# A change to a kernel

A Trainium2 kernel in raw Bass. Each change is traced through the code before it is run; then its result is given, and at the end why.

## The inputs

The reference program's inputs, by name, type and shape:

~~~text
dense_ctx: float32 [512, 16]
ids: int32 [512, 32]
tbl_0: float32 [1250, 32]
tbl_1: float32 [12500, 32]
tbl_2: float32 [125000, 32]
tbl_3: float32 [12500, 32]
tbl_4: float32 [125000, 32]
tbl_5: float32 [12500, 32]
tbl_6: float32 [12500, 32]
tbl_7: float32 [1000, 32]
tbl_8: float32 [1000, 32]
tbl_9: float32 [12500, 32]
tbl_10: float32 [1000, 32]
tbl_11: float32 [125000, 32]
tbl_12: float32 [125000, 32]
tbl_13: float32 [12500, 32]
tbl_14: float32 [125000, 32]
tbl_15: float32 [125000, 32]
tbl_16: float32 [1000, 32]
tbl_17: float32 [1000, 32]
tbl_18: float32 [12500, 32]
tbl_19: float32 [1000, 32]
tbl_20: float32 [125000, 32]
tbl_21: float32 [1250, 32]
tbl_22: float32 [1000, 32]
tbl_23: float32 [1000, 32]
tbl_24: float32 [1250, 32]
tbl_25: float32 [1250, 32]
tbl_26: float32 [1250, 32]
tbl_27: float32 [1250, 32]
tbl_28: float32 [1000, 32]
tbl_29: float32 [1250, 32]
tbl_30: float32 [1250, 32]
tbl_31: float32 [1000, 32]
W_top1: float32 [272, 512]
b_top1: float32 [512]
W_top2: float32 [512, 256]
b_top2: float32 [256]
W_top3: float32 [256, 1]
L0_rec_filter_0: float32 [1, 1024, 128]
L0_rec_filter_1: float32 [1, 4096, 128]
~~~

## The kernel

This version passes the check below. Lines that stand in the diff are not repeated here, as marked.

~~~python
from contextlib import ExitStack
import numpy as np
import concourse.bass as bass
from concourse import mybir
BATCH, FIELDS, DIM, MAPS = 512, 32, 32, 128
DENSE, HID1, HID2 = 16, 512, 256
P = 128
TILES = BATCH // P
D_GROUP = 4
GROUPS_TILE = DIM // D_GROUP
GROUPS = TILES * GROUPS_TILE
CHUNKS = GROUPS * D_GROUP
SHIFTS = FIELDS // 2
TAIL = FIELDS // 2
KQ = SHIFTS * FIELDS // P
# ... lines 16 to 23 stand in the diff
ACT_N, DVE_N = D_GROUP * ACT_C, D_GROUP * DVE_C
ACT_RING, DVE_RING, PROD_RING = 2, 4, 2 * ACT_C
# ... lines 26 to 42 stand in the diff
        def sb(name, shape, dt=f32):
            return ctx.enter_context(nc.sbuf_tensor("sb_" + name, shape, dt))
        def sem(name):
            return ctx.enter_context(nc.semaphore(name))
        ids_sb = sb("ids", [P, TILES, FIELDS], i32)
        ids_next = sb("ids_next", [P, FIELDS], i32)
        rows_next = sb("rows_next", [P, FIELDS, DIM])
# ... lines 50 to 61 stand in the diff
        w0t_b = sb("w0t_b", [P, MAPS])
        w0t_hi = sb("w0t_hi", [P, MAPS], f32r)
        w0t_r = sb("w0t_r", [P, MAPS], f32r)
        ident = sb("ident", [P, P])
        ident_r = sb("ident_r", [P, P], f32r)
        c1_hi = sb("c1_hi", [P, 2, D_GROUP * P], f32r)
        c1_lo = sb("c1_lo", [P, 2, D_GROUP * P], f32r)
        w1_raw = sb("w1_raw", [P, FIELDS, MAPS])
        w1_hi = sb("w1_hi", [P, FIELDS * MAPS], f32r)
        w1_lo = sb("w1_lo", [P, FIELDS * MAPS], f32r)
        prod = sb("prod", [P, PROD_RING, BANK])
        gpair = sb("gpair", [P, 2 * BANK])
        gsum = sb("gsum", [P, D_GROUP, BANK])
        gfold = sb("gfold", [P, D_GROUP, BANK // 2])
        acc = sb("acc", [P, 2, D_GROUP, 2 * MAPS])
        c2 = sb("c2", [P, D_GROUP, MAPS])
        s1 = sb("s1", [P, TILES, D_GROUP * P])
        s2 = sb("s2", [P, TILES, D_GROUP * MAPS])
        wt1 = sb("wt1", [P, 2, HID1])
        wt1_d = sb("wt1_d", [DENSE, HID1])
        wt2 = sb("wt2", [P, HID1 // P, HID2])
        wt3 = sb("wt3", [P, HID2 // P])
        bt1 = sb("bt1", [P, HID1 // P])
        bt2 = sb("bt2", [P, HID2 // P])
        dense_sb = sb("dense", [P, TILES, DENSE])
        dense_t = sb("dense_t", [DENSE, BATCH])
        f1 = sb("f1", [P, BATCH])
        f2b = sb("f2b", [P, TILES, MAPS])
        f2 = sb("f2", [P, BATCH])
        s_half = sb("s_half", [P, 2, TILES, 2 * P])
        h1 = sb("h1", [P, HID1 // P, BATCH])
        h2 = sb("h2", [P, HID2 // P, BATCH])
        y_sb = sb("y", [1, BATCH])
        banks = [ctx.enter_context(nc.psum_tensor(f"bank{i}", [P, BANK], f32)) for i in range(8)]
# ... lines 96 to 115 stand in the diff
            sp.dma_start(ids_sb[:, :, :], ids.rearrange("(t p) f -> p t f", p=P)).then_inc(ids_in, 16)
            sp.dma_start(w1_raw[:, :, :], w1.rearrange("(h m) n -> m h n", m=MAPS)).then_inc(w1_in, 16)
            sp.dma_start(wt1[:, :, :], w_top1[0:2 * P, :].rearrange("(k p) n -> p k n", p=P)).then_inc(mlp_in, 16)
            sp.dma_start(wt1_d[:, :], w_top1[2 * P:2 * P + DENSE, :]).then_inc(mlp_in, 16)
            sp.dma_start(wt2[:, :, :], w_top2.rearrange("(k p) n -> p k n", p=P)).then_inc(mlp_in, 16)
            sp.dma_start(wt3[:, :], w_top3.rearrange("(k p) o -> p (k o)", p=P),
                         allow_slow_non_contiguous=True).then_inc(mlp_in, 16)
            sp.dma_start(bt1[:, :], b_top1.rearrange("(k p) -> p k", p=P),
                         allow_slow_non_contiguous=True).then_inc(mlp_in, 16)
# ... lines 125 to 130 stand in the diff
        @block.gpsimd
        def _(pool):
            def wait(semaphore, value):
                if not isinstance(value, int) or value > 0:
                    pool.wait_ge(semaphore, value)
            def settle():
                pool.sem_inc(settled, 1)
            def gather(src_ids, f):
                nc.gpsimd.indirect_dma_start(
                    out=rows_next[:, f, :], out_offset=None, in_=tables[f],
                    in_offset=bass.IndirectOffsetOnAxis(ap=src_ids, axis=0)).then_inc(gathered[f // F_BLOCK], 16)
            def switch_tile(t):
                for block_sem in gathered:
                    pool.wait_ge(block_sem, 16 * F_BLOCK * (t + 1))
                pool.wait_ge(xs_ready, GROUPS_TILE * t)
                pool.wait_ge(row_steps, ROW_STEPS * GROUPS_TILE * t)
                settle()
                nc.gpsimd.tensor_copy(emb[:, :, :], rows_next[:, :, :].rearrange("p f d -> p d f")).then_inc(emb_ready, 1)
                pool.wait_ge(emb_ready, t)
# ... lines 150 to 170 stand in the diff
            def add_products(g, c):
                wait(sums, SUM_N * g + 2 * c)
                if c == 0:
                    wait(folded, g)
                pool.wait_ge(products, ACT_N * g + ACT_C * (c + 1))
                both = prod[:, (c % 2) * ACT_C:(c % 2 + 1) * ACT_C, :].rearrange("p k n -> p (k n)")
                nc.gpsimd.tensor_tensor(out=gpair[:, :], in0=both[:, 0:2 * BANK], in1=both[:, 2 * BANK:4 * BANK],
                                        op=ALU.add).then_inc(sums, 1)
                pool.wait_ge(sums, SUM_N * g + 2 * c + 1)
                nc.gpsimd.tensor_tensor(out=gsum[:, c, :], in0=gpair[:, 0:BANK], in1=gpair[:, BANK:2 * BANK],
                                        op=ALU.add).then_inc(sums, 1)
            def fold(g):
                pool.wait_ge(sums, SUM_N * (g + 1))
                wait(final_steps, 3 * g)
                nc.gpsimd.tensor_tensor(out=gfold[:, :, :], in0=gsum[:, :, 0:BANK // 2], in1=gsum[:, :, BANK // 2:BANK],
                                        op=ALU.add).then_inc(folded, 1)
            nc.gpsimd.memset(ident[:, :], 0.0).then_inc(ident_steps, 1)
            pool.wait_ge(ident_steps, 1)
            nc.gpsimd.affine_select(out=ident[:, :], in_=ident[:, :], compare_op=ALU.not_equal, fill=1.0, base=0,
                                    pattern=[[-1, P]], channel_multiplier=1).then_inc(ident_steps, 1)
            pool.wait_ge(ids_in, 16)
            for f in range(FIELDS):
                gather(ids_sb[:, 0, f:f + 1], f)
            pool.wait_ge(emb_first, BLOCKS)
            stage_rows(0, 0, 0)
            stage_scalars(0, 0)
            stage_rows(1, 1, D_GROUP)
            def batch_tile(t, last):
                for j in range(GROUPS_TILE):
                    g = GROUPS_TILE * t + j
                    for c in range(D_GROUP):
                        q = D_GROUP * j + c
                        if not last:
                            if q == 0:
# ... lines 205 to 222 stand in the diff
            batch_tile(0, False)
            with pool.Fori(1, TILES - 1) as t:
                batch_tile(t, False)
# ... lines 226 to 256 stand in the diff
                    hi, lo = (x[:, parity, c * P:(c + 1) * P] for x in (c1_hi, c1_lo))
# ... lines 258 to 266 stand in the diff
                            k = ACT_C * c + ACT_BANKS.index(hq)
                            if not (first and k < ACT_RING):
                                pe.wait_ge(products, ACT_N * g + k + 1 - ACT_RING)
                            bank, full = ps_act[k % ACT_RING], act_full
                        else:
                            k = DVE_C * c + DVE_BANKS.index(hq)
                            if not (first and k < DVE_RING):
                                pe.wait_ge(stt_done, STT_N * g + H_BANK * (k + 1 - DVE_RING))
                            bank, full = ps_dve[k % DVE_RING], dve_full
                        cols = slice(hq * BANK, (hq + 1) * BANK)
                        nc.tensor.matmul(bank[:, :], hi, w1_hi[:, cols], start=True, stop=False)
                        nc.tensor.matmul(bank[:, :], hi, w1_lo[:, cols], start=False, stop=False)
                        nc.tensor.matmul(bank[:, :], lo, w1_hi[:, cols], start=False, stop=True).then_inc(full, 1)
            def turn_features(tiles):
                part = mlp_part(tiles)
                if part == 0:
                    pe.wait_ge(mlp_in, 16 * MLP_DMAS)
                else:
                    pe.wait_ge(h2_ready, HID2 // P)
                for i, t in enumerate(range(tiles.start, tiles.stop)):
                    last = nc.tensor.transpose(ps_turn[0:DENSE, i * P:(i + 1) * P], dense_sb[:, t, :], ident[:, :])
                last.then_inc(mlp_turned, 1)
                pe.wait_ge(mlp_fold, 4 * (part + 1))
                for i, t in enumerate(range(tiles.start, tiles.stop)):
                    last = nc.tensor.transpose(ps_c1[:, i * P:(i + 1) * P], f2b[:, t, :], ident[:, :])
                last.then_inc(mlp_turned, 1)
            def mlp(tiles):
                part, cols = mlp_part(tiles), slice(tiles.start * P, tiles.stop * P)
                n = cols.stop - cols.start
                pe.wait_ge(mlp_copied, 2 * (part + 1))
                for m in range(HID1 // P):
                    if m == 2:
                        pe.wait_ge(products, ACT_N * GROUPS)
                    if m == 2 and part:
                        pe.wait_ge(y_ready, part)
                    maps, bank = slice(m * P, (m + 1) * P), banks[m]
                    nc.tensor.matmul(bank[:, 0:n], wt1[:, 0, maps], f1[:, cols], start=True, stop=False)
                    nc.tensor.matmul(bank[:, 0:n], wt1[:, 1, maps], f2[:, cols], start=False, stop=False)
                    nc.tensor.matmul(bank[:, 0:n], wt1_d[:, maps], dense_t[:, cols], start=False, stop=True).then_inc(h1_full, 1)
                for m in range(HID2 // P):
                    for k in range(HID1 // P):
                        if m == 0:
                            pe.wait_ge(h1_ready, HID1 // P * part + max(k, 1) + 1)
                        last = nc.tensor.matmul(banks[m][:, 0:n], wt2[:, k, m * P:(m + 1) * P], h1[:, k, cols],
                                                start=k == 0, stop=k == HID1 // P - 1)
                    last.then_inc(h2_full, 1)
                for k in range(HID2 // P):
                    pe.wait_ge(h2_ready, HID2 // P * part + k + 1)
                    last = nc.tensor.matmul(banks[2][0:1, 0:n], wt3[:, k:k + 1], h2[:, k, cols], start=k == 0, stop=k == HID2 // P - 1)
# ... lines 316 to 365 stand in the diff
                            continue
                        i = ACT_BANKS.index(hq)
                        k = ACT_C * c + i
                        if i == 0 and (c >= 2 or not first):
                            act.wait_ge(sums, SUM_N * g + 2 * (c - 2) + 1)
                        act.wait_ge(act_full, ACT_N * g + k + 1)
                        for j in range(H_BANK):
                            h = hq * H_BANK + j
                            cols = slice(j * MAPS, (j + 1) * MAPS)
                            last_product = nc.scalar.activation(prod[:, k % PROD_RING, cols], ps_act[k % ACT_RING][:, cols],
                                                                ACT.Copy, scale=xs[:, parity, c, h:h + 1])
                        last_product.then_inc(products, 1)
            def copy_features(tiles):
                part, cols = mlp_part(tiles), slice(tiles.start * P, tiles.stop * P)
                n = cols.stop - cols.start
                act.wait_ge(mlp_turned, 2 * part + 1)
# ... lines 382 to 394 stand in the diff
                part, cols = mlp_part(tiles), slice(tiles.start * P, tiles.stop * P)
                n = cols.stop - cols.start
                if part:
                    copy_features(tiles)
                for m in range(HID1 // P):
                    act.wait_ge(h1_full, HID1 // P * part + m + 1)
                    nc.scalar.activation(h1[:, m, cols], banks[m][:, 0:n], ACT.Relu, bias=bt1[:, m:m + 1]).then_inc(h1_ready, 1)
                for m in range(HID2 // P):
                    act.wait_ge(h2_full, HID2 // P * part + m + 1)
                    nc.scalar.activation(h2[:, m, cols], banks[m][:, 0:n], ACT.Relu, bias=bt2[:, m:m + 1]).then_inc(h2_ready, 1)
                act.wait_ge(y_full, part + 1)
# ... lines 406 to 419 stand in the diff
            dve.wait_ge(w0_steps, 2)
            nc.vector.tensor_tensor(out=w0m[:, :, :], in0=w0m[:, :, :], in1=w0m_b[:, :, :], op=ALU.add)
# ... lines 422 to 429 stand in the diff
            for i in range(BLOCKS):
                fields = slice(i * F_BLOCK, (i + 1) * F_BLOCK)
                dve.wait_ge(gathered[i], 16 * F_BLOCK)
# ... lines 433 to 442 stand in the diff
                nc.vector.scalar_tensor_tensor(out=c1_lo[:, parity, :], in0=ps_c1[:, :], scalar=0.0,
                                               in1=c1_hi[:, parity, :].bitcast(f32), op0=ALU.max,
                                               op1=ALU.subtract).then_inc(lo_ready, 1)
                dve.wait_ge(c1_free, n)
                nc.vector.scalar_tensor_tensor(out=s1[:, tile, :], in0=ps_c1[:, :], scalar=0.0, in1=s1[:, tile, :],
                                               op0=ALU.max, op1=ALU.add).then_inc(c1_free, 1)
            def finish(n, parity, tile, step):
                if step == 0:
                    dve.wait_ge(folded, n + 1)
                    nc.vector.tensor_tensor(out=acc[:, parity, :, :], in0=acc[:, parity, :, :], in1=gfold[:, :, :],
                                            op=ALU.add).then_inc(final_steps, 1)
                elif step == 1:
                    dve.wait_ge(final_steps, 3 * n + 1)
                    nc.vector.tensor_tensor(out=c2[:, :, :], in0=acc[:, parity, :, 0:MAPS],
                                            in1=acc[:, parity, :, MAPS:2 * MAPS], op=ALU.add).then_inc(final_steps, 1)
                else:
                    dve.wait_ge(final_steps, 3 * n + 2)
                    nc.vector.scalar_tensor_tensor(out=s2[:, tile, :], in0=c2[:, :, :].rearrange("p d n -> p (d n)"),
                                                   scalar=0.0, in1=s2[:, tile, :], op0=ALU.max,
                                                   op1=ALU.add).then_inc(final_steps, 1)
            def group(g, parity, tile_next, tile_before, first=False, last=False):
                dve.wait_ge(xs_ready, g + 1)
                for c in range(D_GROUP):
                    if c == D_GROUP - 1 and not first:
# ... lines 467 to 474 stand in the diff
                            fold_features(EARLY)
                        if hq in ACT_BANKS:
                            continue
                        k = DVE_C * c + DVE_BANKS.index(hq)
                        if c == 1 and not first and k > DVE_C:
                            finish(g - 1, 1 - parity, tile_before, k - DVE_C - 1)
                        dve.wait_ge(dve_full, DVE_N * g + k + 1)
                        bank = ps_dve[k % DVE_RING]
                        for j in range(H_BANK):
                            h = hq * H_BANK + j
                            half = acc[:, parity, c, (i % 2) * MAPS:(i % 2 + 1) * MAPS]
                            source = bank[:, j * MAPS:(j + 1) * MAPS]
                            x_h = xs[:, parity, c, h:h + 1]
                            if i < 2:
                                ins = nc.vector.tensor_scalar(half, source, x_h, None, ALU.mult)
                            else:
                                dve.wait_ge(stt_done, STT_N * g + H_BANK * k + j - 1)
                                ins = nc.vector.scalar_tensor_tensor(out=half, in0=source, scalar=x_h, in1=half,
                                                                     op0=ALU.mult, op1=ALU.add)
                            ins.then_inc(stt_done, 1)
                            i += 1
            def fold_features(tiles):
                part = mlp_part(tiles)
                f1_t = f1[:, :].rearrange("p (t b) -> p t b", t=TILES)
                for m, (src, dst) in enumerate(((s2, f2b[:, tiles, :]), (s1, f1_t[:, tiles, :]))):
                    nc.vector.tensor_tensor(out=s_half[:, m, tiles, :], in0=src[:, tiles, 0:2 * P],
                                            in1=src[:, tiles, 2 * P:4 * P], op=ALU.add).then_inc(mlp_fold, 1)
                    dve.wait_ge(mlp_fold, 4 * part + 2 * m + 1)
                    nc.vector.tensor_tensor(out=dst, in0=s_half[:, m, tiles, 0:P], in1=s_half[:, m, tiles, P:2 * P],
                                            op=ALU.add).then_inc(mlp_fold, 1)
            dve.wait_ge(sums_zeroed, 2)
            for kq in range(KQ):
                make_pairs(0, kq)
            low_part(0, 0, 0)
            group(0, 0, 0, 0, first=True)
            with dve.Fori(0, (GROUPS - 2) // 2) as i:
                group(2 * i + 1, 1, (i + 1) // 4, i // 4)
                group(2 * i + 2, 0, (2 * i + 3) // 8, (2 * i + 1) // 8)
            group(GROUPS - 1, 1, None, TILES - 1, last=True)
            dve.wait_ge(stt_done, STT_N * GROUPS)
            for step in range(3):
                finish(GROUPS - 1, 1, TILES - 1, step)
            dve.wait_ge(final_steps, 3 * GROUPS)
            fold_features(LATE)
def kernel(**inputs):
    import concourse.bacc as bacc
    from concourse.bass_utils import run_bass_kernel_spmd
    nc = bacc.Bacc("TRN2", target_bir_lowering=False, num_devices=1)
    h, k = np.arange(FIELDS)[None, :], np.arange(SHIFTS + 1)[:, None]
# ... lines 524 to 546 stand in the diff
~~~

## The check

Each version is built for the chip and then run in the instruction-level simulator with its race detector on. The run must end, and the outputs must be finite and agree with the reference within bounds. A version can fail by a data race, a semaphore race, a deadlock, NaN or inf, wrong values, a read of memory that it has not written, or a refusal by the build. The simulator fills memory that was never written with NaN and refuses most reads of bytes that still belong to an earlier tile.

## Change 1, to the kernel above

~~~diff
--- before.py
+++ after.py
@@ -16,8 +16,7 @@
 BANK = 512
 H_BANK = BANK // MAPS
 HQ = FIELDS // H_BANK
-LOW_ROW = 3 * FIELDS
-TAIL_ROW = 2 * FIELDS
+TAIL_ROWS = 4 * TAIL
 ACT_BANKS = (0, 2, 4, 6)
 DVE_BANKS = tuple(hq for hq in range(HQ) if hq not in ACT_BANKS)
 ACT_C, DVE_C = len(ACT_BANKS), len(DVE_BANKS)
@@ -26,17 +25,20 @@
 STT_N = DVE_N * H_BANK
 SUM_N = 2 * D_GROUP
 assert ACT_C == 4 and ACT_N % ACT_RING == 0 and DVE_N % DVE_RING == 0 and ACT_N % PROD_RING == 0
-TURN_AT = {(0, 0): 0, (0, 3): 1, (0, 6): 2, (1, 3): 3, (1, 7): 4, (2, 3): 5}
-USES = 2 + KQ
+TURN_AT = (2, 7)
+EVACUATE_AT = (3, 0)
+PAIRS_AT = {(0, 3): 0, (0, 5): 1, (0, 7): 2, (1, 3): 3}
+LOADS = 2 * (P // FIELDS)
 L1_AT = {(1, 1): 0, (1, 5): 1, (2, 1): 2, (2, 5): 3, (2, 7): 4}
 HIGH_AT, LOW_AT = (3, 0), (3, 1)
 BLOCKS = 4
 F_BLOCK = FIELDS // BLOCKS
+GATHER_CHUNKS = 22
 EARLY = slice(0, TILES - 1)
 LATE = slice(TILES - 1, TILES)
 def mlp_part(tiles):
     return 0 if tiles == EARLY else 1
-def cin_tower(nc, dense, ids, tables, w_top1, b_top1, w_top2, b_top2, w_top3, w0_a, w0_b, select, w1, out):
+def cin_tower(nc, dense, ids, tables, w_top1, b_top1, w_top2, b_top2, w_top3, w0_a, w0_b, w1, out):
     f32, f32r, i32 = mybir.dt.float32, mybir.dt.float32r, mybir.dt.int32
     ALU, ACT = mybir.AluOpType, mybir.ActivationFunctionType
     with ExitStack() as ctx:
@@ -50,12 +52,12 @@
         emb = sb("emb", [P, DIM, FIELDS])
         xs = sb("xs", [P, 2, D_GROUP, FIELDS])
         tail_raw = sb("tail_raw", [P, D_GROUP, TAIL])
-        rows = sb("rows", [P, 2, D_GROUP, P], f32r)
-        rows_t = sb("rows_t", [P, D_GROUP * P], f32r)
+        tails = sb("tails", [P, 2, D_GROUP * TAIL_ROWS], f32r)
+        tails_t = sb("tails_t", [P, 2 * P], f32r)
+        x_rows = sb("x_rows", [P, 2, P])
+        x_t = sb("x_t", [P, P])
         x_own = sb("x_own", [P, D_GROUP * P])
         pairs = sb("pairs", [P, KQ, D_GROUP * P])
-        select_raw = sb("select_raw", [P, 1 + KQ, P])
-        select_r = sb("select_r", [P, 1 + KQ, P], f32r)
         w0m = sb("w0m", [P, KQ, MAPS])
         w0m_b = sb("w0m_b", [P, KQ, MAPS])
         w0t = sb("w0t", [P, MAPS])
@@ -96,20 +98,22 @@
         ps_turn, ps_c1 = banks[0], banks[1]
         ps_act, ps_dve = banks[2:2 + ACT_RING], banks[2 + ACT_RING:]
         ids_in, w0_in, w1_in, mlp_in = map(sem, ("ids_in", "w0_in", "w1_in", "mlp_in"))
-        w0_zeroed, sums_zeroed, select_in = map(sem, ("w0_zeroed", "sums_zeroed", "select_in"))
+        sums_zeroed = sem("sums_zeroed")
         ids_staged, emb_first, emb_ready, settled = map(sem, ("ids_staged", "emb_first", "emb_ready", "settled"))
         gathered = [sem(f"gathered_{i}") for i in range(BLOCKS)]
         ident_steps, ident_ready, w0_steps, w1_hi_ready, w1_lo_ready = map(sem, ("ident_steps", "ident_ready", "w0_steps", "w1_hi_ready", "w1_lo_ready"))
-        xs_ready, row_steps, pairs_ready, select_ready = map(sem, ("xs_ready", "row_steps", "pairs_ready", "select_ready"))
+        xs_ready, row_steps, pairs_ready, tail_used = map(sem, ("xs_ready", "row_steps", "pairs_ready", "tail_used"))
         turned, evacuated, l1_done = map(sem, ("turned", "evacuated", "l1_done"))
+        written, spread, sp_settled = map(sem, ("written", "spread", "sp_settled"))
         hi_ready, lo_ready, c1_free = map(sem, ("hi_ready", "lo_ready", "c1_free"))
         act_full, dve_full, products, stt_done = map(sem, ("act_full", "dve_full", "products", "stt_done"))
         sums, folded, final_steps = map(sem, ("sums", "folded", "final_steps"))
         mlp_fold, mlp_turned, mlp_copied = map(sem, ("mlp_fold", "mlp_turned", "mlp_copied"))
         h1_full, h1_ready, h2_full, h2_ready = map(sem, ("h1_full", "h1_ready", "h2_full", "h2_ready"))
         y_full, y_ready, stored = map(sem, ("y_full", "y_ready", "stored"))
-        ROW_STEPS = 5
-        W0_DMAS, MLP_DMAS = 10, 7
+        ROW_STEPS = 4
+        W0_DMAS, MLP_DMAS = 4, 7
+        turned_x = nc.dram_tensor("turned_x", (2, 2 * FIELDS, D_GROUP * P), f32).ap()
         block = ctx.enter_context(nc.Block())
         @block.sync
         def _(sp):
@@ -125,6 +129,34 @@
             sp.dma_start(bt2[:, :], b_top2.rearrange("(k p) -> p k", p=P),
                          allow_slow_non_contiguous=True).then_inc(mlp_in, 16)
             sp.dma_start(dense_sb[:, :, :], dense.rearrange("(t p) f -> p t f", p=P)).then_inc(mlp_in, 16)
+            def spread_rows(n, parity):
+                slot, row = turned_x[parity], D_GROUP * P
+                if not isinstance(n, int) or n >= 2:
+                    sp.wait_ge(spread, 16 * LOADS * (n - 1))
+                    sp.sem_inc(sp_settled, 1)
+                sp.wait_ge(evacuated, 2 * n + 1)
+                sp.sem_inc(sp_settled, 1)
+                for half in range(2):
+                    dst = bass.AP(slot.tensor, slot.offset + half * FIELDS * row, [[P, D_GROUP], [row, FIELDS], [1, P]])
+                    sp.dma_start(dst, x_t[:, :]).then_inc(written, 16)
+                sp.wait_ge(written, 32 * (n + 1))
+                sp.sem_inc(sp_settled, 1)
+                if not isinstance(n, int) or n >= 1:
+                    sp.wait_ge(pairs_ready, KQ * n)
+                    sp.sem_inc(sp_settled, 1)
+                for a in range(P // FIELDS):
+                    sp.dma_start(x_own[a * FIELDS:(a + 1) * FIELDS, :], slot[0:FIELDS, :]).then_inc(spread, 16)
+                if not isinstance(n, int) or n >= 1:
+                    sp.wait_ge(l1_done, n)
+                    sp.sem_inc(sp_settled, 1)
+                for a in range(P // FIELDS):
+                    src = bass.AP(slot.tensor, slot.offset + a * row, [[row, FIELDS], [P // FIELDS * row, KQ], [1, row]])
+                    sp.dma_start(pairs[a * FIELDS:(a + 1) * FIELDS, :, :], src).then_inc(spread, 16)
+            spread_rows(0, 0)
+            spread_rows(1, 1)
+            with sp.Fori(1, GROUPS // 2) as i:
+                spread_rows(2 * i, 0)
+                spread_rows(2 * i + 1, 1)
             sp.wait_ge(y_ready, 2)
             sp.dma_start(out.rearrange("b o -> o b"), y_sb[:, :]).then_inc(stored, 16)
             sp.wait_ge(stored, 16)
@@ -150,21 +182,17 @@
                 settle()
             def stage_rows(n, parity, d0):
                 x = emb[:, d0:d0 + D_GROUP, :]
-                x_hi = rows[:, parity, :, 0:FIELDS]
-                spread = lambda ap: ap.unsqueeze(2).to_broadcast([P, D_GROUP, 2, TAIL])
-                x_a, x_b = spread(x[:, :, 0:TAIL]), spread(x[:, :, TAIL:2 * TAIL])
-                slots = rows[:, parity, :, TAIL_ROW:P].rearrange("p d (a s h) -> p d a s h", a=2, s=2)
+                twice = lambda ap: ap.unsqueeze(2).to_broadcast([P, D_GROUP, 2, TAIL])
+                x_a, x_b = twice(x[:, :, 0:TAIL]), twice(x[:, :, TAIL:2 * TAIL])
+                slots = tails[:, parity, :].rearrange("p (d a s h) -> p d a s h", d=D_GROUP, a=2, s=2)
                 wait(row_steps, ROW_STEPS * n)
                 settle()
-                nc.gpsimd.tensor_copy(x_hi, x).then_inc(row_steps, 1)
+                nc.gpsimd.tensor_copy(x_rows[:, parity, :].rearrange("p (d f) -> p d f", d=D_GROUP), x).then_inc(row_steps, 1)
                 nc.gpsimd.tensor_tensor(out=tail_raw[:, :, :], in0=x[:, :, 0:TAIL], in1=x[:, :, TAIL:2 * TAIL],
                                         op=ALU.mult).then_inc(row_steps, 1)
                 nc.gpsimd.tensor_tensor(out=slots[:, :, :, 0, :], in0=x_a, in1=x_b, op=ALU.mult).then_inc(row_steps, 1)
-                pool.wait_ge(row_steps, ROW_STEPS * n + 1)
-                nc.gpsimd.tensor_tensor(out=rows[:, parity, :, FIELDS:2 * FIELDS], in0=x, in1=x_hi.bitcast(f32),
-                                        op=ALU.subtract).then_inc(row_steps, 1)
                 pool.wait_ge(row_steps, ROW_STEPS * n + 3)
-                nc.gpsimd.tensor_tensor(out=slots[:, :, :, 1, :], in0=spread(tail_raw[:, :, :]),
+                nc.gpsimd.tensor_tensor(out=slots[:, :, :, 1, :], in0=twice(tail_raw[:, :, :]),
                                         in1=slots[:, :, :, 0, :].bitcast(f32), op=ALU.subtract).then_inc(row_steps, 1)
             def stage_scalars(d0, parity):
                 nc.gpsimd.tensor_copy(xs[:, parity, :, :], emb[:, d0:d0 + D_GROUP, 0:FIELDS]).then_inc(xs_ready, 1)
@@ -205,18 +233,18 @@
                                 nc.gpsimd.tensor_copy(ids_next[:, :], ids_sb[:, t + 1, :]).then_inc(ids_staged, 1)
                                 pool.wait_ge(ids_staged, t + 1)
                                 settle()
-                            if q < 24:
-                                for f in range(q * FIELDS // 24, (q + 1) * FIELDS // 24):
+                            if q < GATHER_CHUNKS:
+                                for f in range(q * FIELDS // GATHER_CHUNKS, (q + 1) * FIELDS // GATHER_CHUNKS):
                                     gather(ids_next[:, f:f + 1], f)
                         if c == 1 and not (last and j == GROUPS_TILE - 1):
                             wait(products, ACT_N * g)
                             wait(stt_done, STT_N * g)
                             settle()
                             stage_scalars(D_GROUP * ((j + 1) % GROUPS_TILE), (j + 1) % 2)
-                        if c == 2 and not (last and j >= GROUPS_TILE - 2):
+                        if c == 1 and not (last and j >= GROUPS_TILE - 2):
                             if j == GROUPS_TILE - 2:
                                 switch_tile(t + 1)
-                            pool.wait_ge(turned, USES * g + 1)
+                            pool.wait_ge(turned, g + 1)
                             stage_rows(g + 2, j % 2, D_GROUP * ((j + 2) % GROUPS_TILE))
                         add_products(g, c)
                     fold(g)
@@ -226,31 +254,32 @@
             batch_tile(TILES - 1, True)
         @block.tensor
         def _(pe):
-            def turn(n, parity, u):
-                if u == 0:
-                    pe.wait_ge(pairs_ready, KQ * n)
-                    pe.wait_ge(row_steps, ROW_STEPS * (n + 1))
-                    for d in range(D_GROUP):
-                        last = nc.tensor.transpose(ps_turn[:, d * P:(d + 1) * P].bitcast(f32r), rows[:, parity, d, :], ident_r[:, :])
-                else:
-                    if u <= 2:
-                        pe.wait_ge(evacuated, 2 * n + u)
-                    else:
-                        pe.wait_ge(pairs_ready, KQ * n + u - 2)
-                    last = nc.tensor.matmul(ps_turn[:, :], select_r[:, u - 1, :], rows_t[:, :], start=True, stop=True)
+            def turn(n, parity):
+                pe.wait_ge(row_steps, ROW_STEPS * (n + 1))
+                if not isinstance(n, int) or n >= 1:
+                    pe.wait_ge(evacuated, 2 * n)
+                nc.tensor.transpose(ps_turn[:, 0:P], x_rows[:, parity, :], ident[:, :])
+                for j in range(2):
+                    last = nc.tensor.transpose(ps_turn[:, (j + 1) * P:(j + 2) * P].bitcast(f32r),
+                                               tails[:, parity, j * P:(j + 1) * P], ident_r[:, :])
                 last.then_inc(turned, 1)
             def layer1(n, step):
                 if step == 0:
-                    pe.wait_ge(evacuated, 2 * n + 1)
-                    pe.wait_ge(c1_free, n)
-                    nc.tensor.matmul(ps_c1[:, :], w0t_r[:, :], rows_t[:, :], start=True, stop=False)
+                    pe.wait_ge(evacuated, 2 * n + 2)
+                    if not isinstance(n, int) or n >= 1:
+                        pe.wait_ge(c1_free, n)
+                    by_parity = ps_c1[:, :].rearrange("p (j s b) -> p s j b", s=2, b=P)
+                    for s in range(2):
+                        rows = slice(s * TAIL_ROWS, (s + 1) * TAIL_ROWS)
+                        last = nc.tensor.matmul(by_parity[:, s], w0t_r[rows, :], tails_t[rows, :], start=s == 0, stop=False)
+                    last.then_inc(tail_used, 1)
                 else:
                     kq = step - 1
                     pe.wait_ge(pairs_ready, KQ * n + step)
                     last = nc.tensor.matmul(ps_c1[:, :], w0m[:, kq, :], pairs[:, kq, :], start=False, stop=step == KQ)
                     if step == KQ:
                         last.then_inc(l1_done, 1)
-            def group(g, parity, first=False, last=False):
+            def group(g, parity, first=False, before_last=False, last=False):
                 pe.wait_ge(hi_ready, g + 1)
                 pe.wait_ge(lo_ready, g + 1)
                 for c in range(D_GROUP):
@@ -258,9 +287,9 @@
                     for hq in range(HQ):
                         if last and (c, hq) == (3, 0):
                             turn_features(EARLY)
+                        if (c, hq) == TURN_AT and not (last or before_last):
+                            turn(g + 2, parity)
                         if not last:
-                            if (c, hq) in TURN_AT:
-                                turn(g + 1, 1 - parity, TURN_AT[c, hq])
                             if (c, hq) in L1_AT:
                                 layer1(g + 1, L1_AT[c, hq])
                         if hq in ACT_BANKS:
@@ -316,50 +345,51 @@
                 last.then_inc(y_full, 1)
             pe.wait_ge(ident_steps, 2)
             pe.wait_ge(ident_ready, 1)
-            pe.wait_ge(select_ready, 1)
-            for u in range(USES):
-                turn(0, 0, u)
-            pe.wait_ge(w0_steps, 4)
+            turn(0, 0)
+            turn(1, 1)
+            pe.wait_ge(w0_steps, 5)
             for step in range(KQ + 1):
                 layer1(0, step)
             pe.wait_ge(w1_hi_ready, 1)
             pe.wait_ge(w1_lo_ready, 1)
             group(0, 0, first=True)
-            with pe.Fori(0, (GROUPS - 2) // 2) as i:
+            with pe.Fori(0, (GROUPS - 2) // 2 - 1) as i:
                 group(2 * i + 1, 1)
                 group(2 * i + 2, 0)
+            group(GROUPS - 3, 1)
+            group(GROUPS - 2, 0, before_last=True)
             group(GROUPS - 1, 1, last=True)
             mlp(EARLY)
             turn_features(LATE)
             mlp(LATE)
         @block.scalar
         def _(act):
-            act.dma_start(select_raw[:, :, :], select.rearrange("s p m -> p s m")).then_inc(select_in, 16)
             for src, dst in (w0_a, w0m), (w0_b, w0m_b):
                 act.dma_start(dst[:, :, :], src[0:KQ * P, :].rearrange("(k p) n -> p k n", p=P)).then_inc(w0_in, 16)
-            act.wait_ge(w0_zeroed, 2)
             for src, dst in (w0_a, w0t), (w0_b, w0t_b):
-                for row in range(TAIL_ROW, P, TAIL):
-                    act.dma_start(dst[row:row + TAIL, :], src[KQ * P:KQ * P + TAIL, :]).then_inc(w0_in, 16)
+                repeated = bass.AP(src.tensor, src.offset + KQ * P * MAPS, [[0, P // TAIL], [MAPS, TAIL], [1, MAPS]])
+                act.dma_start(dst[:, :], repeated).then_inc(w0_in, 16)
             act.wait_ge(w1_in, 16)
             nc.scalar.activation(w1_hi[:, :], w1_raw[:, :, :].rearrange("p h n -> p (h n)"), ACT.Copy).then_inc(w1_hi_ready, 1)
-            def evacuate(n, u):
-                if u == 0:
-                    act.wait_ge(l1_done, n)
-                else:
-                    act.wait_ge(pairs_ready, KQ * n)
-                act.wait_ge(turned, USES * n + u + 1)
-                nc.scalar.activation((x_own if u else rows_t)[:, :], ps_turn[:, :], ACT.Copy).then_inc(evacuated, 1)
+            def evacuate(n):
+                later = not isinstance(n, int) or n >= 1
+                act.wait_ge(turned, n + 1)
+                if later:
+                    act.wait_ge(written, 32 * n)
+                nc.scalar.activation(x_t[:, :], ps_turn[:, 0:P], ACT.Copy).then_inc(evacuated, 1)
+                if later:
+                    act.wait_ge(tail_used, n)
+                nc.scalar.activation(tails_t[:, :], ps_turn[:, P:3 * P], ACT.Copy).then_inc(evacuated, 1)
             def high_part(n, parity):
                 act.wait_ge(l1_done, n + 1)
                 nc.scalar.activation(c1_hi[:, parity, :], ps_c1[:, :], ACT.Relu).then_inc(hi_ready, 1)
-            def group(g, parity, first=False, last=False):
+            def group(g, parity, first=False, before_last=False, last=False):
                 act.wait_ge(xs_ready, g + 1)
                 for c in range(D_GROUP):
                     for hq in range(HQ):
+                        if (c, hq) == EVACUATE_AT and not (last or before_last):
+                            evacuate(g + 2)
                         if not last:
-                            if TURN_AT.get((c, hq), 2) < 2:
-                                evacuate(g + 1, TURN_AT[c, hq])
                             if (c, hq) == HIGH_AT:
                                 high_part(g + 1, 1 - parity)
                         if hq not in ACT_BANKS:
@@ -382,13 +412,15 @@
                 nc.scalar.activation(dense_t[:, cols], ps_turn[0:DENSE, 0:n], ACT.Copy).then_inc(mlp_copied, 1)
                 act.wait_ge(mlp_turned, 2 * part + 2)
                 nc.scalar.activation(f2[:, cols], ps_c1[:, 0:n], ACT.Copy).then_inc(mlp_copied, 1)
-            for u in range(2):
-                evacuate(0, u)
+            evacuate(0)
             high_part(0, 0)
+            evacuate(1)
             group(0, 0, first=True)
-            with act.Fori(0, (GROUPS - 2) // 2) as i:
+            with act.Fori(0, (GROUPS - 2) // 2 - 1) as i:
                 group(2 * i + 1, 1)
                 group(2 * i + 2, 0)
+            group(GROUPS - 3, 1)
+            group(GROUPS - 2, 0, before_last=True)
             group(GROUPS - 1, 1, last=True)
             copy_features(EARLY)
             for tiles in (EARLY, LATE):
@@ -406,14 +438,10 @@
                 nc.scalar.activation(y_sb[:, cols], banks[2][0:1, 0:n], ACT.Copy).then_inc(y_ready, 1)
         @block.vector
         def _(dve):
-            nc.vector.memset(w0t[:, :], 0.0).then_inc(w0_zeroed, 1)
-            nc.vector.memset(w0t_b[:, :], 0.0).then_inc(w0_zeroed, 1)
             nc.vector.memset(s1[:, :, :], 0.0).then_inc(sums_zeroed, 1)
             nc.vector.memset(s2[:, :, :], 0.0).then_inc(sums_zeroed, 1)
             dve.wait_ge(ident_steps, 2)
             nc.vector.tensor_copy(ident_r[:, :], ident[:, :]).then_inc(ident_ready, 1)
-            dve.wait_ge(select_in, 16)
-            nc.vector.tensor_copy(select_r[:, :, :], select_raw[:, :, :]).then_inc(select_ready, 1)
             dve.wait_ge(w0_in, 16 * W0_DMAS)
             nc.vector.memset(w0m_b[0:FIELDS, 0, :], 0.0).then_inc(w0_steps, 1)
             nc.vector.tensor_tensor(out=w0t[:, :], in0=w0t[:, :], in1=w0t_b[:, :], op=ALU.add).then_inc(w0_steps, 1)
@@ -422,8 +450,10 @@
             nc.vector.tensor_copy(w0t_hi[:, :], w0t[:, :])
             nc.vector.tensor_copy(w0t_r[:, :], w0t[:, :]).then_inc(w0_steps, 1)
             dve.wait_ge(w0_steps, 3)
-            nc.vector.tensor_tensor(out=w0t_r[LOW_ROW:P, :], in0=w0t[LOW_ROW:P, :], in1=w0t_hi[LOW_ROW:P, :].bitcast(f32),
-                                    op=ALU.subtract).then_inc(w0_steps, 1)
+            for row in range(TAIL_ROWS // 2, P, TAIL_ROWS):
+                rows = slice(row, row + TAIL_ROWS // 2)
+                nc.vector.tensor_tensor(out=w0t_r[rows, :], in0=w0t[rows, :], in1=w0t_hi[rows, :].bitcast(f32),
+                                        op=ALU.subtract).then_inc(w0_steps, 1)
             dve.wait_ge(w1_hi_ready, 1)
             nc.vector.tensor_tensor(out=w1_lo[:, :], in0=w1_raw[:, :, :].rearrange("p h n -> p (h n)"),
                                     in1=w1_hi[:, :].bitcast(f32), op=ALU.subtract).then_inc(w1_lo_ready, 1)
@@ -433,10 +463,8 @@
                 nc.vector.tensor_copy(emb[:, :, fields], rows_next[:, fields, :].rearrange("p f d -> p d f")).then_inc(emb_first, 1)
             def make_pairs(n, kq):
                 if kq == 0:
-                    dve.wait_ge(l1_done, n)
-                    dve.wait_ge(evacuated, 2 * (n + 1))
-                dve.wait_ge(turned, USES * n + kq + 3)
-                nc.vector.tensor_tensor(out=pairs[:, kq, :], in0=ps_turn[:, :], in1=x_own[:, :],
+                    dve.wait_ge(spread, 16 * LOADS * (n + 1))
+                nc.vector.tensor_tensor(out=pairs[:, kq, :], in0=pairs[:, kq, :], in1=x_own[:, :],
                                         op=ALU.mult).then_inc(pairs_ready, 1)
             def low_part(n, parity, tile):
                 dve.wait_ge(hi_ready, n + 1)
@@ -467,8 +495,8 @@
                         dve.wait_ge(final_steps, 3 * g)
                     i = 0
                     for hq in range(HQ):
-                        if TURN_AT.get((c, hq), 0) >= 2 and not last:
-                            make_pairs(g + 1, TURN_AT[c, hq] - 2)
+                        if (c, hq) in PAIRS_AT and not last:
+                            make_pairs(g + 1, PAIRS_AT[c, hq])
                         if (c, hq) == LOW_AT and not last:
                             low_part(g + 1, 1 - parity, tile_next)
                         if last and (c, hq) == (2, 0):
@@ -524,23 +552,17 @@
     other = (h + k) % FIELDS
     rows_a = (h * FIELDS + other).reshape(-1)[:SHIFTS * FIELDS + TAIL]
     rows_b = (other * FIELDS + h).reshape(-1)[:SHIFTS * FIELDS + TAIL]
-    select = np.zeros((1 + KQ, P, KQ, FIELDS), np.float32)
-    for s in range(1 + KQ):
-        for a in range(P // FIELDS):
-            for b in range(FIELDS):
-                f = b if s == 0 else other[(s - 1) * (P // FIELDS) + a, b]
-                select[s, [f, FIELDS + f], a, b] = 1.0
     filter_0 = np.asarray(inputs["L0_rec_filter_0"])[0]
     arrays = {"dense_ctx": inputs["dense_ctx"], "ids": inputs["ids"]}
     arrays |= {f"tbl_{f}": inputs[f"tbl_{f}"] for f in range(FIELDS)}
     arrays |= {name: inputs[name] for name in ("W_top1", "b_top1", "W_top2", "b_top2", "W_top3")}
     arrays |= {"w0_a": filter_0[rows_a], "w0_b": filter_0[rows_b],
-               "select": select.reshape(1 + KQ, P, P), "w1": np.asarray(inputs["L0_rec_filter_1"])[0]}
+               "w1": np.asarray(inputs["L0_rec_filter_1"])[0]}
     arrays = {name: np.ascontiguousarray(a) for name, a in arrays.items()}
     ap = {name: nc.dram_tensor(name, a.shape, mybir.dt.from_np(a.dtype), kind="ExternalInput").ap()
           for name, a in arrays.items()}
     y = nc.dram_tensor("y", (BATCH, 1), mybir.dt.float32, kind="ExternalOutput").ap()
     cin_tower(nc, ap["dense_ctx"], ap["ids"], [ap[f"tbl_{f}"] for f in range(FIELDS)], ap["W_top1"], ap["b_top1"],
-              ap["W_top2"], ap["b_top2"], ap["W_top3"], ap["w0_a"], ap["w0_b"], ap["select"], ap["w1"], y)
+              ap["W_top2"], ap["b_top2"], ap["W_top3"], ap["w0_a"], ap["w0_b"], ap["w1"], y)
     r = run_bass_kernel_spmd(nc, [arrays], core_ids=[0])
     return r.results[0]["y"]
~~~

### Trace

1. Hunks in order.
- Constants: `TAIL_ROWS` = 64, new `TURN_AT`, `EVACUATE_AT`, `PAIRS_AT`, `LOADS` = 8, `GATHER_CHUNKS` = 22; `select` is dropped.
- Buffers: `rows`, `rows_t`, `select_*` go; `tails`, `tails_t`, `x_rows`, `x_t` come. Semaphores `tail_used`, `written`, `spread`, `sp_settled` and DRAM `turned_x` come.
- SP: `spread_rows` sends x through DRAM into `x_own` and `pairs`.
- Pool: four row steps, staging moved to c == 1.
- PE: `turn` makes three transposes; layer 1 step 0 becomes two 64-row matmuls into `ps_c1`.
- ACT: `evacuate` copies `x_t` and `tails_t`; `w0t` loads are repeated reads.
- DVE: memsets go, `w0t_r` gets two subtractions, `make_pairs` multiplies in place. Host: `select` removed.

2. Does the DRAM layout give the right pairs? `x_rows` is (d f), so `x_t` has partition d*32+f. The write AP `[[P, D_GROUP], [row, FIELDS], [1, P]]` puts it at row f, column d*128+b, and again at row f+32. `x_own` partition a*32+h gets row h. `pairs` partition a*32+h, slot kq, reads row a+h+4kq, at most 3+31+12 = 46 of 64. The host uses k = 4kq+a and `(h + k) % FIELDS`. They agree.

3. Is every byte of `turned_x` and `x_t` ordered? `sp.wait_ge(evacuated, 2 * n + 1)` precedes the write; `sp.wait_ge(written, 32 * (n + 1))` precedes the reads; `act.wait_ge(written, 32 * n)` precedes the next `x_t` copy. Slot reuse at n = 2 waits `spread` 128, which is all of n = 0. Could loads of n = 1 supply that count? Loads of n = 1 follow `pairs_ready` >= 4, and that follows `spread` >= 128 in `make_pairs(0, 0)`. At n = 17 the same chain gives 2048. The shared count is safe despite concurrent DMAs.

4. `x_own` is reloaded after `pairs_ready` >= 4n, and `pairs` after `l1_done` >= n, so DVE and PE have finished with n-1. DVE waits for `spread` 128(n+1), the full total. These close.

5. Start-up cycle? PE `turn(0)` needs `row_steps` 4; ACT raises `evacuated` to 2; PE `turn(1)` needs 8 and 2. SP needs `evacuated` 1, then loads. DVE makes pairs at `spread` 128, PE finishes layer 1, ACT passes `l1_done` 1 in `high_part`. Then `evacuate(1)` needs `turned` 2, `written` 32 and `tail_used` 1, all met. No cycle.

6. Steady state, g = 10. Pool at c = 1 waits `turned` 11, raised two groups before, and stages n = 12. PE at (2,7) waits `row_steps` 52 and `evacuated` 24, the latter from ACT at (3,0) of group 9. ACT at c = 2 needs only `sums` for c = 0, which Pool does first. `evacuate(12)` at (3,0) needs `turned` 13, `written` 384 and `tail_used` 12, the last from (1,1) of group 10. `make_pairs(11, 0)` needs `spread` 1536, whose SP iteration needs `evacuated` 23 and `l1_done` 11, both from group 9 or earlier. No cycle.

7. Last trips. PE and ACT run groups 1 to 28 in 14 loop trips, then 29 and 30; turn 31 is in group 29. SP runs n = 0 to 31. DVE still pairs n = 31 in group 30. Counts agree.

8. Tile switch: at j = 6, c = 1, q = 25, all 22 gather chunks have been issued by q = 21. `stage_scalars` precedes `switch_tile`, so `xs_ready` reaches 8(t+1); `row_steps` 32(t+1) came at j = 5. The `row_steps` wait of `+ 3` covers both inputs of the low tail. Closed.

9. Weights: each 64-row block is (a, s, h), with a = 1 at rows 32 to 63 and 96 to 127. `range(TAIL_ROWS // 2, P, TAIL_ROWS)` gives 32 and 96, so the low weights land there. `w0_steps` is 3 + 2 = 5, as PE waits. `w0t` is filled wholly by 8 x 16 rows, so the removed memsets leave nothing unwritten; `W0_DMAS` = 4 matches 2 + 2.

10. Operand shapes: `repeated` is [8,16,128] against `dst[:, :]` [128,128], and the `turned_x` write is 3-D against 2-D `x_t`. Element counts and orders agree. Whether the builder wants equal ranks is not shown; this stays a small risk. SBUF use shrinks.

11. Layer 1, step 0: `for s in range(2)` issues `matmul(by_parity[:, s], w0t_r[rows, :], tails_t[rows, :], start=s == 0, stop=False)`. Rows are 0:64, then 64:128. For s, columns (2j+s)*128+b take d = 2j+s, which matches the transposed tails. Is the second `start=False` harmful? The first clears the bank's bits over all four quadrants, so s = 1 overwrites its own columns and the later matmuls add. Values are right.

12. Are the two matmuls allowed to overlap in the bank? They contract over 64 partitions starting at 0 and at 64, so they sit in different row tiles of one tiling. Both write 128 output partitions of `ps_c1`, bank 1, in every quadrant. The Trainium skill's PSUM page says that different row tiles may not access the same bank at the same time, that software must synchronise them, and that such writes into one bank and quadrant raise a collision. Disjoint columns do not exempt them.

13. What separates them? No wait stands between s = 0 and s = 1; only `last.then_inc(tail_used, 1)` after s = 1 exists. The Trainium skill's TensorE page says matmuls start and end in program order, yet different row groups run concurrently, about 4 ns apart. With 256 moving columns each, the two write streams overlap. In-order completion therefore does not separate the accesses. This stays open as a bank conflict, on every `layer1(n, 0)`.

14. Neighbours: `layer1(n, 1)` is a full-array matmul using both row halves, after a `pairs_ready` wait that does not name the tail matmuls. The three transposes in `turn` use all 128 rows, so no such pair arises in `ps_turn`. `tails_t` reuse is held by `tail_used`, and `c1_free` holds the bank against DVE and, through `hi_ready`, ACT.

15. Weighing: the semaphore chains, layout and weights close. The remaining fault is the pair of unsynchronised row-tile writes into bank 1, met first in `layer1(0, 0)`. Whether the check's detector models row tiles on one engine is uncertain, and a pass follows if it does not. Next comes the rank mismatch of step 10, a build risk. The forecast is a PSUM bank conflict, held with moderate confidence.

Verdict before the run: it fails with a data race (chance of passing: 46 in 100).

### Result

The version failed with a data race.

~~~text
PsumBankConflict: PSUM bank conflict (core 0): PE WRITE(bank1) and the earlier PE WRITE(bank1) both use PSUM bank 1, partitions 0-31, and nothing orders them: the earlier instruction is PE instruction #7 and engine PE is only synchronized with PE instructions through #3. PSUM collision: two Tensor Engine matmuls from different row tiles (stationary operands at SBUF partitions 0 and 64, tiling mode 64x128) write the same PSUM bank quadrant (partitions 0-127 and 0-127) without ordering. The PE array runs different row tiles of one tiling mode concurrently; on trn2 this is NRT error 1004 (PSUM_COLLISION) at 4 or more fp32 columns per matmul and silently wrong sums at 1-2 columns.
Prior Instruction I-1677 :  PE Matmult wait:S[evacuated]>=2 out=[dt.float32@bank1_set:[[512, 128], [256, 2], [1, 128]]] in=[dt.float32r@sb_tails_t_set:[[256, 64], [1, 256]], dt.float32r@sb_w0t_r_set:[[128, 64], [1, 128]]] start_tensor_calc=True stop_tensor_calc=False tile_size=(64, 128) tile_position=(0, 0) 
Current Instruction I-1678 :  PE Matmult out=[dt.float32@bank1_set+128:[[512, 128], [256, 2], [1, 128]]] in=[dt.float32r@sb_tails_t_set+16384:[[256, 64], [1, 256]], dt.float32r@sb_w0t_r_set+8192:[[128, 64], [1, 128]]] start_tensor_calc=False stop_tensor_calc=False tile_size=(64, 128) tile_position=(64, 0)  update:S[tail_used]++1
~~~

## Trying a fix

Steps 12 and 13 already name this fault: I-1677 and I-1678 are the s = 0 and s = 1 matmuls of `layer1(0, 0)`, row tiles at partitions 0 and 64, both writing bank 1. A repair must hold s = 1 until s = 0 completes.

~~~diff
--- before.py
+++ after.py
@@ -272,6 +272,7 @@
                     for s in range(2):
                         rows = slice(s * TAIL_ROWS, (s + 1) * TAIL_ROWS)
-                        last = nc.tensor.matmul(by_parity[:, s], w0t_r[rows, :], tails_t[rows, :], start=s == 0, stop=False)
-                    last.then_inc(tail_used, 1)
+                        if s:
+                            pe.wait_ge(tail_used, 2 * n + 1)
+                        nc.tensor.matmul(by_parity[:, s], w0t_r[rows, :], tails_t[rows, :], start=s == 0, stop=False).then_inc(tail_used, 1)
                 else:
                     kq = step - 1
@@ -379,5 +380,5 @@
                 nc.scalar.activation(x_t[:, :], ps_turn[:, 0:P], ACT.Copy).then_inc(evacuated, 1)
                 if later:
-                    act.wait_ge(tail_used, n)
+                    act.wait_ge(tail_used, 2 * n)
                 nc.scalar.activation(tails_t[:, :], ps_turn[:, P:3 * P], ACT.Copy).then_inc(evacuated, 1)
             def high_part(n, parity):
~~~

Each `layer1(n, 0)` now raises `tail_used` twice, so 2n + 1 means that s = 0 of n is complete, and ACT's 2n means both matmuls of n - 1. PE waits only on work it has already issued, so no cycle appears. The full-array matmul that follows changes tiling mode, much as the 16-row `wt1_d` matmul shares a bank with full ones in the passing kernel. The main risk is a later fault that this stop hid. Chance of passing: 77 in 100.

The patched version passed the check.

The run confirms the patch, in the simulator only and not on a chip. It cures the fault: s = 1 now starts after s = 0 has completed. It gives up the overlap of the two row tiles. The cause's "must hold s = 1 until s = 0 completes" is too strong: outputs in different PSUM banks would also avoid the collision. The printed code shows no other place to mend.

## Why change 1 failed

The rule that decides is on the Trainium skill's PSUM page: two matmuls in different row tiles of one tiling may not write one bank and quadrant at the same time, and software must separate them. That page measured error 1004 at four or more fp32 columns per matmul, and these matmuls have 256, so the version is wrong on a chip too. Before the change, step 0 was a single matmul over all 128 rows, so step 0 had no two row tiles.

The trace in hindsight. The forecast of the failure was right. Steps 12 and 13 decided it, and both hold: the first found the two row tiles in one bank, the second found no wait and did not take program order for protection. The result settles the doubt in step 15 whether the detector models row tiles. The rank doubt of step 10 rested on builder behaviour that was not shown; the build was accepted, so it closes. The patched version leaves those accesses alone, and it passed. With the patch, `tail_used` counts two per n, so the 12 of step 6 becomes 24.

To carry over. When a change splits a contraction into matmuls of one tiling over partial partition ranges that start at different row groups, check that their outputs share no PSUM bank and quadrant or that a wait or an explicit drain separates them; disjoint columns and program order are not enough.
